# A change to a kernel

A Trainium2 kernel in raw Bass. Each change is traced through the code before it is run; then its result is given, and at the end why.

## The inputs

From the reference program:

~~~python
kernel_name = 'mk_adj_resnorm_d2_adj_r2_2b12ed'
_drawn_inputs = setup_inputs
def setup_inputs(seed: int=0):
    np.random.seed(seed)
    _w = jnp.asarray
    def _rec_inputs():
        import jax
        import jax.numpy as jnp
        _gk = jax.random.key(seed)
        x = -0.000929 + 1 * jax.random.normal(jax.random.fold_in(_gk, 1), (2048, 128), jnp.float32)
        _w = (1.0 + jnp.arange(2048, dtype=jnp.float32)) ** (-0.5)
        _w = _w / _w.mean()
        _pij = jnp.clip(0.000976562 * _w[:, None] * _w[None, :], 0.0, 1.0)
        _a = jax.random.uniform(jax.random.fold_in(_gk, 2), (2048, 2048)) < _pij
        _a = jnp.logical_or(_a, jnp.eye(2048, dtype=bool))
        _af = _a.astype(jnp.float32)
        _af = _af * jax.random.uniform(jax.random.fold_in(_gk, 3), (2048, 2048), jnp.float32, 0.05, 1)
        adj = _af
        return (x, adj)
    x, adj = _rec_inputs()
    def _L0_gnn_setup():
        import jax, jax.numpy as jnp
        import numpy as np
        N = 4096
        D = 128
        key = jax.random.key(seed)
        kx, ka, kw1, kw2 = jax.random.split(key, 4)
        x = jax.random.normal(kx, (N, D), dtype=jnp.float32)
        A = jax.random.uniform(ka, (N, N), dtype=jnp.float32)
        s = 0.05
        W1 = jax.random.normal(kw1, (D, D), dtype=jnp.float32) * s
        b1 = jnp.zeros((D,), dtype=jnp.float32)
        W2 = jax.random.normal(kw2, (D, D), dtype=jnp.float32) * s
        b2 = jnp.zeros((D,), dtype=jnp.float32)
        return {'x': x, 'A': A, 'W1': W1, 'b1': b1, 'W2': W2, 'b2': b2}
    _L0_gnn_all = _L0_gnn_setup()
    _L0_gnn_in = {k: v for k, v in _L0_gnn_all.items() if k in ('W1', 'b1', 'W2', 'b2')}
    del _L0_gnn_all
    def _L1_gnn_setup():
        import jax, jax.numpy as jnp
        import numpy as np
        N = 4096
        F_IN = 128
        FILTERS = 128
        EDGE_PROB = 0.004
        key = jax.random.key(seed)
        k_x, k_a, k_w1, k_w2, k_w3 = jax.random.split(key, 5)
        x = jax.random.normal(k_x, (N, F_IN), dtype=jnp.float32)
        A = (jax.random.uniform(k_a, (N, N)) < EDGE_PROB).astype(jnp.float32)
        scale = 1.0 / np.sqrt(F_IN)
        W1 = jax.random.normal(k_w1, (F_IN, FILTERS), dtype=jnp.float32) * scale
        W2 = jax.random.normal(k_w2, (F_IN, FILTERS), dtype=jnp.float32) * scale
        W3 = jax.random.normal(k_w3, (F_IN, FILTERS), dtype=jnp.float32) * scale
        return {'x': x, 'A': A, 'W1': W1, 'W2': W2, 'W3': W3}
    _L1_gnn_all = _L1_gnn_setup()
    _L1_gnn_in = {k: v for k, v in _L1_gnn_all.items() if k in ('W1', 'W2', 'W3')}
    del _L1_gnn_all
    return {'x': x, 'adj': adj, 'L0_gnn_W1': _L0_gnn_in['W1'], 'L0_gnn_b1': _L0_gnn_in['b1'], 'L0_gnn_W2': _L0_gnn_in['W2'], 'L0_gnn_b2': _L0_gnn_in['b2'], 'L1_gnn_W1': _L1_gnn_in['W1'], 'L1_gnn_W2': _L1_gnn_in['W2'], 'L1_gnn_W3': _L1_gnn_in['W3']}
def setup_inputs(seed=0):
    import zlib
    import numpy as np
    out = dict(_drawn_inputs(seed))
    spreads = {'L0_gnn_b1': (0.0, 0.1), 'L0_gnn_b2': (0.0, 0.1)}
    factors = {}
    for name, (base, spread) in spreads.items():
        noise = np.random.default_rng([zlib.crc32(name.encode()), seed]).standard_normal(out[name].shape)
        drawn = base * np.exp(spread * noise) if base else spread * noise
        out[name] = jnp.asarray(drawn.astype(out[name].dtype))
    for name, factor in factors.items():
        out[name] = (out[name] * factor).astype(out[name].dtype)
    return out
~~~

## The kernel

This version passes the check below.

~~~python
from contextlib import ExitStack
import concourse.bass as bass
from concourse import mybir
P = 128
N = 2048
D = 128
TILES = N // P
CHUNK = 512
CHUNKS = N // CHUNK
TPC = CHUNK // P
HOPS = 5
NORMED = (1, 4)
POST_AT = 2
EPS = 1e-5
F32 = mybir.dt.float32
ALU = mybir.AluOpType
ACT = mybir.ActivationFunctionType
W1, W2, V1, V2, V3, B1, B2 = 0, D, 2 * D, 3 * D, 4 * D, 5 * D, 5 * D + 1
PARAMS = 5 * D + 2
NORM_STEPS = 5
def graph_layers(nc: bass.Bass, a_t, x_t, x_rows, params, out_rows):
    with ExitStack() as ctx:
        def sb(name, shape, dt=F32):
            return ctx.enter_context(nc.sbuf_tensor(name, shape, dt))
        def psum(name, shape, dt=F32):
            return ctx.enter_context(nc.psum_tensor(name, shape, dt))
        def sem(name):
            return ctx.enter_context(nc.semaphore(name))
        adj = sb("adj", [P, CHUNKS, TILES, CHUNK])
        nodes = sb("nodes", [P, TILES, D])
        operand = sb("operand", [P, 2, TILES, D])
        xt = sb("xt", [P, N])
        par = sb("par", [P, PARAMS])
        ident = sb("ident", [P, P])
        chunk_t = sb("chunk_t", [P, CHUNK])
        stats = sb("stats", [P, TPC, 6])
        moments = sb("moments", [P, TPC, 2])
        deviation = sb("deviation", [P, TPC])
        rstd = sb("rstd", [P, TPC])
        sums = psum("sums", [P, CHUNKS, CHUNK])
        turned = psum("turned", [P, TPC, D])
        weighted = psum("weighted", [P, TPC, D])
        adj_in = [sem(f"adj_in{j}") for j in range(CHUNKS)]
        x_t_in = sem("x_t_in")
        x_in = sem("x_in")
        params_in = sem("params_in")
        ident_zero = sem("ident_zero")
        ident_ready = sem("ident_ready")
        chunk_summed = sem("chunk_summed")
        chunk_evacuated = sem("chunk_evacuated")
        post_multiplied = sem("post_multiplied")
        taken_over = sem("taken_over")
        first_multiplied = sem("first_multiplied")
        residual_added = sem("residual_added")
        norm_step = sem("norm_step")
        deviation_ready = sem("deviation_ready")
        out_stored = sem("out_stored")
        block = ctx.enter_context(nc.Block())
        def groups_of(hop, c):
            return operand[:, hop % 2, bass.ts(c, TPC), :]
        @block.sync
        def _(sp):
            sp.dma_start(par[:], params).then_inc(params_in, 16)
            sp.dma_start(xt[:], x_t).then_inc(x_t_in, 16)
            for c in range(CHUNKS):
                for j in range(TILES // TPC):
                    if c >= 1:
                        sp.wait_ge(adj_in[j], 16 * c)
                    sp.dma_start(adj[:, c, j * TPC:(j + 1) * TPC, :],
                                 a_t[c, :, j * TPC:(j + 1) * TPC, :]).then_inc(adj_in[j], 16)
                if c == 0:
                    sp.dma_start(nodes[:], x_rows).then_inc(x_in, 16)
            for c in range(CHUNKS):
                sp.wait_ge(norm_step, (CHUNKS + c + 1) * NORM_STEPS)
                sp.dma_start(out_rows[:, c * TPC:(c + 1) * TPC, :],
                             nodes[:, c * TPC:(c + 1) * TPC, :]).then_inc(out_stored, 16)
            sp.wait_ge(out_stored, 16 * CHUNKS)
        @block.gpsimd
        def _(pool):
            nc.gpsimd.memset(ident[:], 0.0).then_inc(ident_zero, 1)
            pool.wait_ge(ident_zero, 1)
            nc.gpsimd.affine_select(out=ident[:], in_=ident[:], compare_op=ALU.not_equal, fill=1.0, base=0,
                                    pattern=[[-1, P]], channel_multiplier=1).then_inc(ident_ready, 1)
        @block.tensor
        def _(pe):
            def post(hop, c):
                g = hop * CHUNKS + c
                pe.wait_ge(chunk_evacuated, g + 1)
                pe.wait_ge(taken_over, CHUNKS + g)
                for t in range(TPC):
                    tile = chunk_t[:, t * P:(t + 1) * P]
                    if hop in (1, 2, 3):
                        last = nc.tensor.transpose(turned[:, t, :], tile, ident[:])
                    if hop != 1:
                        w = {0: W2, 2: V1, 3: V2, 4: V3}[hop]
                        last = nc.tensor.matmul(weighted[:, t, :], tile, par[:, w:w + D], start=True, stop=True)
                last.then_inc(post_multiplied, 1)
            def chunk(hop, c, before):
                for k in range(TILES):
                    if hop == 0 and k % TPC == 0:
                        pe.wait_ge(adj_in[k // TPC], 16 * c + 16)
                    if isinstance(c, int) and c == 0 and k % TPC == 0:
                        pe.wait_ge(taken_over, hop * CHUNKS + k // TPC + 1)
                    if k == POST_AT and before:
                        post(*before)
                    last = nc.tensor.matmul(sums[:, c, :], operand[:, hop % 2, k, :], adj[:, c, k, :],
                                            start=(k == 0), stop=(k == TILES - 1))
                last.then_inc(chunk_summed, 1)
            pe.wait_ge(params_in, 16)
            pe.wait_ge(x_t_in, 16)
            for g in range(CHUNKS):
                for t in range(TPC):
                    last = nc.tensor.matmul(sums[:, g, t * D:(t + 1) * D], xt[:, (g * TPC + t) * P:(g * TPC + t + 1) * P],
                                            par[:, W1:W1 + D], start=True, stop=True)
                last.then_inc(first_multiplied, 1)
            pe.wait_ge(ident_ready, 1)
            for hop in range(HOPS):
                chunk(hop, 0, (hop - 1, CHUNKS - 1) if hop else None)
                with pe.Fori(1, CHUNKS) as c:
                    chunk(hop, c, (hop, c - 1))
            post(HOPS - 1, CHUNKS - 1)
        @block.scalar
        def _(act):
            def deviations(n):
                act.wait_ge(norm_step, n * NORM_STEPS + 3)
                nc.scalar.activation(deviation[:], moments[:, :, 1], ACT.Sqrt).then_inc(deviation_ready, 1)
            def chunk(hop, c):
                g = hop * CHUNKS + c
                act.wait_ge(chunk_summed, g + 1)
                if hop == 0:
                    nc.scalar.activation(chunk_t[:], sums[:, c, :], ACT.Relu, bias=par[:, B1:B1 + 1]
                                         ).then_inc(chunk_evacuated, 1)
                elif hop == 1:
                    nc.scalar.activation(chunk_t[:], sums[:, c, :], ACT.Relu, bias=par[:, B2:B2 + 1]
                                         ).then_inc(chunk_evacuated, 1)
                    deviations(c)
                else:
                    nc.scalar.activation(chunk_t[:], sums[:, c, :], ACT.Copy).then_inc(chunk_evacuated, 1)
                if hop == HOPS - 1:
                    deviations(CHUNKS + c)
            for hop in range(HOPS):
                with act.Fori(0, CHUNKS) as c:
                    chunk(hop, c)
        @block.vector
        def _(dve):
            def normalise(n, c):
                step = n * NORM_STEPS
                for t in range(TPC):
                    last = nc.vector.bn_stats(stats[:, t, :], nodes[:, bass.ds(c * TPC + t, 1), :])
                last.then_inc(norm_step, 1)
                dve.wait_ge(norm_step, step + 1)
                for t in range(TPC):
                    last = nc.vector.bn_aggr(moments[:, t, :], stats[:, t, :])
                last.then_inc(norm_step, 1)
                dve.wait_ge(norm_step, step + 2)
                nc.vector.tensor_scalar(moments[:, :, 1], moments[:, :, 1], EPS, None, ALU.add).then_inc(norm_step, 1)
                dve.wait_ge(deviation_ready, n + 1)
                nc.vector.reciprocal(rstd[:], deviation[:]).then_inc(norm_step, 1)
                dve.wait_ge(norm_step, step + 4)
                for t in range(TPC):
                    tile = nodes[:, bass.ds(c * TPC + t, 1), :]
                    last = nc.vector.tensor_scalar(tile, tile, moments[:, t, 0:1], rstd[:, t:t + 1],
                                                   ALU.subtract, ALU.mult)
                last.then_inc(norm_step, 1)
            def chunk(hop, c):
                g = hop * CHUNKS + c
                group = nodes[:, bass.ts(c, TPC), :]
                laid = operand[:, (hop + 1) % 2, bass.ts(c, TPC), :]
                dve.wait_ge(post_multiplied, g + 1)
                if hop == 0:
                    nc.vector.tensor_copy(laid, weighted[:]).then_inc(taken_over, 1)
                elif hop == 1:
                    nc.vector.tensor_tensor(group, turned[:], group, ALU.add).then_inc(residual_added, 1)
                    dve.wait_ge(residual_added, c + 1)
                    normalise(c, c)
                    dve.wait_ge(norm_step, (c + 1) * NORM_STEPS)
                    nc.vector.tensor_copy(laid, group).then_inc(taken_over, 1)
                elif hop < HOPS - 1:
                    nc.vector.tensor_copy(laid, turned[:])
                    nc.vector.scalar_tensor_tensor(group, weighted[:], 1.0 / 3.0, group, ALU.mult, ALU.add
                                                   ).then_inc(taken_over, 1)
                else:
                    nc.vector.scalar_tensor_tensor(group, weighted[:], 1.0 / 3.0, group, ALU.mult, ALU.add
                                                   ).then_inc(taken_over, 1)
                    dve.wait_ge(taken_over, CHUNKS + g + 1)
                    normalise(c + CHUNKS, c)
            for g in range(CHUNKS):
                dve.wait_ge(first_multiplied, g + 1)
                nc.vector.tensor_copy(operand[:, 0, g * TPC:(g + 1) * TPC, :], sums[:, g, :]).then_inc(taken_over, 1)
            dve.wait_ge(x_in, 16)
            for hop in range(HOPS):
                if hop in NORMED:
                    for c in range(CHUNKS):
                        chunk(hop, c)
                else:
                    with dve.Fori(0, CHUNKS) as c:
                        chunk(hop, c)
def kernel(x, adj, L0_gnn_W1, L0_gnn_b1, L0_gnn_W2, L0_gnn_b2, L1_gnn_W1, L1_gnn_W2, L1_gnn_W3):
    import numpy as np
    import concourse.bacc as bacc
    from concourse.bass_utils import run_bass_kernel_spmd
    x, adj = np.asarray(x), np.asarray(adj)
    arrays = {
        "a_t": adj.reshape(CHUNKS, CHUNK, TILES, P).transpose(0, 3, 2, 1),
        "x_t": x.T,
        "x_rows": x.reshape(TILES, P, D).transpose(1, 0, 2),
        "params": np.concatenate([np.asarray(L0_gnn_W1), np.asarray(L0_gnn_W2), np.asarray(L1_gnn_W1),
                                  np.asarray(L1_gnn_W2), np.asarray(L1_gnn_W3),
                                  np.asarray(L0_gnn_b1)[:, None], np.asarray(L0_gnn_b2)[:, None]], axis=1),
    }
    arrays = {name: np.ascontiguousarray(a) for name, a in arrays.items()}
    nc = bacc.Bacc("TRN2", target_bir_lowering=False, num_devices=1)
    ins = [nc.dram_tensor(name, a.shape, F32, kind="ExternalInput").ap() for name, a in arrays.items()]
    out_rows = nc.dram_tensor("out_rows", (P, TILES, D), F32, kind="ExternalOutput").ap()
    graph_layers(nc, *ins, out_rows)
    r = run_bass_kernel_spmd(nc, [arrays], core_ids=[0])
    return np.asarray(r.results[0]["out_rows"]).transpose(1, 0, 2).reshape(N, D)
~~~

## The check

Each version is built for the chip and then run in the instruction-level simulator with its race detector on. The run must end, and the outputs must be finite and agree with the reference within bounds. A version can fail by a data race, a semaphore race, a deadlock, NaN or inf, wrong values, a read of memory that it has not written, or a refusal by the build. The simulator fills memory that was never written with NaN and refuses most reads of bytes that still belong to an earlier tile.

## Change 1, to the kernel above

~~~diff
--- before.py
+++ after.py
@@ -8,16 +8,25 @@
 CHUNK = 512
 CHUNKS = N // CHUNK
 TPC = CHUNK // P
+GROUPS = 4
+STREAMED = TILES // GROUPS - 1
+BLOCKS = GROUPS * STREAMED
+RING = 4
 HOPS = 5
 NORMED = (1, 4)
+WEIGHTED = (0, 2, 3, 4)
+TURNED = (1, 2, 3)
 POST_AT = 2
+EVACUATE_AT = RING
+NORM_STEPS = 5
 EPS = 1e-5
+assert BLOCKS % RING == 0 and TPC == GROUPS == CHUNKS
 F32 = mybir.dt.float32
+F32R = mybir.dt.float32r
 ALU = mybir.AluOpType
 ACT = mybir.ActivationFunctionType
 W1, W2, V1, V2, V3, B1, B2 = 0, D, 2 * D, 3 * D, 4 * D, 5 * D, 5 * D + 1
 PARAMS = 5 * D + 2
-NORM_STEPS = 5
 def graph_layers(nc: bass.Bass, a_t, x_t, x_rows, params, out_rows):
     with ExitStack() as ctx:
         def sb(name, shape, dt=F32):
@@ -26,10 +35,14 @@
             return ctx.enter_context(nc.psum_tensor(name, shape, dt))
         def sem(name):
             return ctx.enter_context(nc.semaphore(name))
-        adj = sb("adj", [P, CHUNKS, TILES, CHUNK])
+        adj = sb("adj", [P, CHUNKS, BLOCKS, CHUNK])
+        resident_high = sb("resident_high", [P, CHUNKS, GROUPS, CHUNK], F32R)
+        resident_low = sb("resident_low", [P, CHUNKS, GROUPS, CHUNK], F32R)
+        ring_high = sb("ring_high", [P, RING, CHUNK], F32R)
+        ring_low = sb("ring_low", [P, RING, CHUNK], F32R)
+        operand_high = sb("operand_high", [P, 2, TILES, D], F32R)
+        operand_low = sb("operand_low", [P, 2, TILES, D], F32R)
         nodes = sb("nodes", [P, TILES, D])
-        operand = sb("operand", [P, 2, TILES, D])
-        xt = sb("xt", [P, N])
         par = sb("par", [P, PARAMS])
         ident = sb("ident", [P, P])
         chunk_t = sb("chunk_t", [P, CHUNK])
@@ -37,39 +50,51 @@
         moments = sb("moments", [P, TPC, 2])
         deviation = sb("deviation", [P, TPC])
         rstd = sb("rstd", [P, TPC])
+        xt = nodes[:].rearrange("p t d -> p (t d)")
+        staged = nodes[:].rearrange("p (j t) d -> p j (t d)", j=GROUPS)
         sums = psum("sums", [P, CHUNKS, CHUNK])
         turned = psum("turned", [P, TPC, D])
         weighted = psum("weighted", [P, TPC, D])
-        adj_in = [sem(f"adj_in{j}") for j in range(CHUNKS)]
+        adj_in = [sem(f"adj_in{j}") for j in range(GROUPS)]
         x_t_in = sem("x_t_in")
         x_in = sem("x_in")
         params_in = sem("params_in")
         ident_zero = sem("ident_zero")
         ident_ready = sem("ident_ready")
+        high_ready = sem("high_ready")
+        low_ready = sem("low_ready")
+        block_used = sem("block_used")
+        resident_high_ready = sem("resident_high_ready")
+        resident_low_ready = sem("resident_low_ready")
+        first_multiplied = sem("first_multiplied")
         chunk_summed = sem("chunk_summed")
         chunk_evacuated = sem("chunk_evacuated")
         post_multiplied = sem("post_multiplied")
+        operand_high_ready = sem("operand_high_ready")
         taken_over = sem("taken_over")
-        first_multiplied = sem("first_multiplied")
         residual_added = sem("residual_added")
         norm_step = sem("norm_step")
         deviation_ready = sem("deviation_ready")
         out_stored = sem("out_stored")
         block = ctx.enter_context(nc.Block())
-        def groups_of(hop, c):
-            return operand[:, hop % 2, bass.ts(c, TPC), :]
         @block.sync
         def _(sp):
+            sp.dma_start(xt, x_t).then_inc(x_t_in, 16)
             sp.dma_start(par[:], params).then_inc(params_in, 16)
-            sp.dma_start(xt[:], x_t).then_inc(x_t_in, 16)
             for c in range(CHUNKS):
-                for j in range(TILES // TPC):
+                for j in range(GROUPS):
+                    k = j * (STREAMED + 1)
                     if c >= 1:
-                        sp.wait_ge(adj_in[j], 16 * c)
-                    sp.dma_start(adj[:, c, j * TPC:(j + 1) * TPC, :],
-                                 a_t[c, :, j * TPC:(j + 1) * TPC, :]).then_inc(adj_in[j], 16)
-                if c == 0:
-                    sp.dma_start(nodes[:], x_rows).then_inc(x_in, 16)
+                        sp.wait_ge(adj_in[j], 32 * c)
+                    sp.dma_start(adj[:, c, j * STREAMED:(j + 1) * STREAMED, :],
+                                 a_t[c, :, k:k + STREAMED, :]).then_inc(adj_in[j], 16)
+                    if c == 0 and j == 0:
+                        sp.wait_ge(first_multiplied, CHUNKS)
+                    if c >= 1:
+                        sp.wait_ge(resident_low_ready, (c - 1) * GROUPS + j + 1)
+                    sp.dma_start(staged[:, j, :], a_t[c, :, k + STREAMED, :]).then_inc(adj_in[j], 16)
+            sp.wait_ge(resident_low_ready, CHUNKS * GROUPS)
+            sp.dma_start(nodes[:], x_rows).then_inc(x_in, 16)
             for c in range(CHUNKS):
                 sp.wait_ge(norm_step, (CHUNKS + c + 1) * NORM_STEPS)
                 sp.dma_start(out_rows[:, c * TPC:(c + 1) * TPC, :],
@@ -89,28 +114,45 @@
                 pe.wait_ge(taken_over, CHUNKS + g)
                 for t in range(TPC):
                     tile = chunk_t[:, t * P:(t + 1) * P]
-                    if hop in (1, 2, 3):
+                    if hop in TURNED:
                         last = nc.tensor.transpose(turned[:, t, :], tile, ident[:])
-                    if hop != 1:
+                    if hop in WEIGHTED:
                         w = {0: W2, 2: V1, 3: V2, 4: V3}[hop]
                         last = nc.tensor.matmul(weighted[:, t, :], tile, par[:, w:w + D], start=True, stop=True)
                 last.then_inc(post_multiplied, 1)
             def chunk(hop, c, before):
+                g = hop * CHUNKS + c
                 for k in range(TILES):
-                    if hop == 0 and k % TPC == 0:
-                        pe.wait_ge(adj_in[k // TPC], 16 * c + 16)
-                    if isinstance(c, int) and c == 0 and k % TPC == 0:
-                        pe.wait_ge(taken_over, hop * CHUNKS + k // TPC + 1)
+                    j, i = k // (STREAMED + 1), k % (STREAMED + 1)
+                    if isinstance(c, int) and i == 0:
+                        pe.wait_ge(taken_over, hop * CHUNKS + j + 1)
                     if k == POST_AT and before:
                         post(*before)
-                    last = nc.tensor.matmul(sums[:, c, :], operand[:, hop % 2, k, :], adj[:, c, k, :],
-                                            start=(k == 0), stop=(k == TILES - 1))
+                    y_high, y_low = operand_high[:, hop % 2, k, :], operand_low[:, hop % 2, k, :]
+                    out = sums[:, c, :]
+                    if i < STREAMED:
+                        n = j * STREAMED + i
+                        a_high, a_low = ring_high[:, n % RING, :], ring_low[:, n % RING, :]
+                        pe.wait_ge(high_ready, g * BLOCKS + n + 1)
+                    else:
+                        a_high, a_low = resident_high[:, c, j, :], resident_low[:, c, j, :]
+                        if hop == 0:
+                            pe.wait_ge(resident_high_ready, c * GROUPS + j + 1)
+                    nc.tensor.matmul(out, y_high, a_high, start=(k == 0), stop=False)
+                    nc.tensor.matmul(out, y_low, a_high, start=False, stop=False)
+                    if i < STREAMED:
+                        pe.wait_ge(low_ready, g * BLOCKS + n + 1)
+                    elif hop == 0:
+                        pe.wait_ge(resident_low_ready, c * GROUPS + j + 1)
+                    last = nc.tensor.matmul(out, y_high, a_low, start=False, stop=(k == TILES - 1))
+                    if i < STREAMED:
+                        last.then_inc(block_used, 1)
                 last.then_inc(chunk_summed, 1)
             pe.wait_ge(params_in, 16)
             pe.wait_ge(x_t_in, 16)
             for g in range(CHUNKS):
-                for t in range(TPC):
-                    last = nc.tensor.matmul(sums[:, g, t * D:(t + 1) * D], xt[:, (g * TPC + t) * P:(g * TPC + t + 1) * P],
+                for t in range(g * TPC, (g + 1) * TPC):
+                    last = nc.tensor.matmul(sums[:, g, t % TPC * D:(t % TPC + 1) * D], xt[:, t * P:(t + 1) * P],
                                             par[:, W1:W1 + D], start=True, stop=True)
                 last.then_inc(first_multiplied, 1)
             pe.wait_ge(ident_ready, 1)
@@ -121,80 +163,142 @@
             post(HOPS - 1, CHUNKS - 1)
         @block.scalar
         def _(act):
+            def evacuate(hop, c):
+                act.wait_ge(chunk_summed, hop * CHUNKS + c + 1)
+                if hop <= 1:
+                    b = (B1, B2)[hop]
+                    nc.scalar.activation(chunk_t[:], sums[:, c, :], ACT.Relu, bias=par[:, b:b + 1]
+                                         ).then_inc(chunk_evacuated, 1)
+                else:
+                    nc.scalar.activation(chunk_t[:], sums[:, c, :], ACT.Copy).then_inc(chunk_evacuated, 1)
             def deviations(n):
                 act.wait_ge(norm_step, n * NORM_STEPS + 3)
                 nc.scalar.activation(deviation[:], moments[:, :, 1], ACT.Sqrt).then_inc(deviation_ready, 1)
-            def chunk(hop, c):
+            def operand_tiles(hop, c):
+                if hop == 1:
+                    act.wait_ge(norm_step, (c + 1) * NORM_STEPS)
+                    source = nodes[:, bass.ts(c, TPC), :]
+                else:
+                    act.wait_ge(post_multiplied, hop * CHUNKS + c + 1)
+                    source = weighted[:] if hop == 0 else turned[:]
+                nc.scalar.activation(operand_high[:, (hop + 1) % 2, bass.ts(c, TPC), :], source, ACT.Copy
+                                     ).then_inc(operand_high_ready, 1)
+            def chunk(hop, c, before):
                 g = hop * CHUNKS + c
-                act.wait_ge(chunk_summed, g + 1)
-                if hop == 0:
-                    nc.scalar.activation(chunk_t[:], sums[:, c, :], ACT.Relu, bias=par[:, B1:B1 + 1]
-                                         ).then_inc(chunk_evacuated, 1)
-                elif hop == 1:
-                    nc.scalar.activation(chunk_t[:], sums[:, c, :], ACT.Relu, bias=par[:, B2:B2 + 1]
-                                         ).then_inc(chunk_evacuated, 1)
-                    deviations(c)
-                else:
-                    nc.scalar.activation(chunk_t[:], sums[:, c, :], ACT.Copy).then_inc(chunk_evacuated, 1)
-                if hop == HOPS - 1:
-                    deviations(CHUNKS + c)
+                for n in range(BLOCKS):
+                    if before:
+                        if n == EVACUATE_AT:
+                            evacuate(*before)
+                        if n == 6 and before[0] in (0, 2, 3):
+                            operand_tiles(*before)
+                        if n == 9 and before[0] in NORMED:
+                            deviations(before[1] + (CHUNKS if before[0] == 4 else 0))
+                        if n == 11 and before[0] == 1:
+                            operand_tiles(*before)
+                    j, i = n // STREAMED, n % STREAMED
+                    if hop == 0 and i == 0:
+                        act.wait_ge(adj_in[j], 32 * c + 32)
+                    if before or n >= RING:
+                        act.wait_ge(block_used, g * BLOCKS + n - RING + 1)
+                    nc.scalar.activation(ring_high[:, n % RING, :], adj[:, c, n, :], ACT.Copy).then_inc(high_ready, 1)
+                    if hop == 0 and i == STREAMED - 1:
+                        nc.scalar.activation(resident_high[:, c, j, :], staged[:, j, :], ACT.Copy
+                                             ).then_inc(resident_high_ready, 1)
+            for g in range(CHUNKS):
+                act.wait_ge(first_multiplied, g + 1)
+                nc.scalar.activation(operand_high[:, 0, g * TPC:(g + 1) * TPC, :], sums[:, g, :], ACT.Copy
+                                     ).then_inc(operand_high_ready, 1)
             for hop in range(HOPS):
-                with act.Fori(0, CHUNKS) as c:
-                    chunk(hop, c)
+                chunk(hop, 0, (hop - 1, CHUNKS - 1) if hop else None)
+                with act.Fori(1, CHUNKS) as c:
+                    chunk(hop, c, (hop, c - 1))
+            evacuate(HOPS - 1, CHUNKS - 1)
+            deviations(2 * CHUNKS - 1)
         @block.vector
         def _(dve):
-            def normalise(n, c):
-                step = n * NORM_STEPS
+            def residual(c):
+                group = nodes[:, c * TPC:(c + 1) * TPC, :]
+                dve.wait_ge(post_multiplied, CHUNKS + c + 1)
+                nc.vector.tensor_tensor(group, turned[:], group, ALU.add).then_inc(residual_added, 1)
+            def add_products(hop, c):
+                group = nodes[:, bass.ts(c, TPC), :]
+                dve.wait_ge(post_multiplied, hop * CHUNKS + c + 1)
+                nc.vector.scalar_tensor_tensor(group, weighted[:], 1.0 / 3.0, group, ALU.mult, ALU.add
+                                               ).then_inc(taken_over, 1)
+            def norm_stats(hop, c):
+                n = c if hop == 1 else c + CHUNKS
+                if hop == 1:
+                    dve.wait_ge(residual_added, c + 1)
+                else:
+                    dve.wait_ge(taken_over, (hop + 1) * CHUNKS + c + 1)
                 for t in range(TPC):
-                    last = nc.vector.bn_stats(stats[:, t, :], nodes[:, bass.ds(c * TPC + t, 1), :])
+                    last = nc.vector.bn_stats(stats[:, t, :], nodes[:, c * TPC + t, :])
                 last.then_inc(norm_step, 1)
-                dve.wait_ge(norm_step, step + 1)
+            def norm_moments(hop, c):
+                n = c if hop == 1 else c + CHUNKS
+                dve.wait_ge(norm_step, n * NORM_STEPS + 1)
                 for t in range(TPC):
                     last = nc.vector.bn_aggr(moments[:, t, :], stats[:, t, :])
                 last.then_inc(norm_step, 1)
-                dve.wait_ge(norm_step, step + 2)
+                dve.wait_ge(norm_step, n * NORM_STEPS + 2)
                 nc.vector.tensor_scalar(moments[:, :, 1], moments[:, :, 1], EPS, None, ALU.add).then_inc(norm_step, 1)
+            def norm_apply(hop, c):
+                n = c if hop == 1 else c + CHUNKS
                 dve.wait_ge(deviation_ready, n + 1)
                 nc.vector.reciprocal(rstd[:], deviation[:]).then_inc(norm_step, 1)
-                dve.wait_ge(norm_step, step + 4)
+                dve.wait_ge(norm_step, n * NORM_STEPS + 4)
                 for t in range(TPC):
-                    tile = nodes[:, bass.ds(c * TPC + t, 1), :]
+                    tile = nodes[:, c * TPC + t, :]
                     last = nc.vector.tensor_scalar(tile, tile, moments[:, t, 0:1], rstd[:, t:t + 1],
                                                    ALU.subtract, ALU.mult)
                 last.then_inc(norm_step, 1)
-            def chunk(hop, c):
+            def operand_tiles(hop, c):
+                dve.wait_ge(operand_high_ready, (hop + 1) * CHUNKS + c + 1)
+                high, low = (o[:, (hop + 1) % 2, bass.ts(c, TPC), :] for o in (operand_high, operand_low))
+                source = {0: weighted[:], 1: nodes[:, bass.ts(c, TPC), :]}.get(hop, turned[:])
+                split = nc.vector.tensor_tensor(low, source, high.bitcast(F32), ALU.subtract)
+                if hop < 2:
+                    split.then_inc(taken_over, 1)
+            def post_step(n, hop, c):
+                if hop == 1:
+                    {6: residual, 7: lambda c: norm_stats(1, c), 8: lambda c: norm_moments(1, c),
+                     9: lambda c: norm_apply(1, c), 11: lambda c: operand_tiles(1, c)}.get(n, lambda c: None)(c)
+                elif hop == 4:
+                    {6: add_products, 7: norm_stats, 8: norm_moments, 9: norm_apply}.get(n, lambda h, c: None)(4, c)
+                elif n == 6:
+                    operand_tiles(hop, c)
+                elif n == 7 and hop >= 2:
+                    add_products(hop, c)
+            def chunk(hop, c, before):
                 g = hop * CHUNKS + c
-                group = nodes[:, bass.ts(c, TPC), :]
-                laid = operand[:, (hop + 1) % 2, bass.ts(c, TPC), :]
-                dve.wait_ge(post_multiplied, g + 1)
-                if hop == 0:
-                    nc.vector.tensor_copy(laid, weighted[:]).then_inc(taken_over, 1)
-                elif hop == 1:
-                    nc.vector.tensor_tensor(group, turned[:], group, ALU.add).then_inc(residual_added, 1)
-                    dve.wait_ge(residual_added, c + 1)
-                    normalise(c, c)
-                    dve.wait_ge(norm_step, (c + 1) * NORM_STEPS)
-                    nc.vector.tensor_copy(laid, group).then_inc(taken_over, 1)
-                elif hop < HOPS - 1:
-                    nc.vector.tensor_copy(laid, turned[:])
-                    nc.vector.scalar_tensor_tensor(group, weighted[:], 1.0 / 3.0, group, ALU.mult, ALU.add
-                                                   ).then_inc(taken_over, 1)
+                for n in range(BLOCKS):
+                    if before:
+                        post_step(n, *before)
+                    j, i = n // STREAMED, n % STREAMED
+                    dve.wait_ge(high_ready, g * BLOCKS + n + 1)
+                    nc.vector.tensor_tensor(ring_low[:, n % RING, :], adj[:, c, n, :],
+                                            ring_high[:, n % RING, :].bitcast(F32), ALU.subtract).then_inc(low_ready, 1)
+                    if hop == 0 and i == STREAMED - 1:
+                        dve.wait_ge(resident_high_ready, c * GROUPS + j + 1)
+                        nc.vector.tensor_tensor(resident_low[:, c, j, :], staged[:, j, :],
+                                                resident_high[:, c, j, :].bitcast(F32), ALU.subtract
+                                                ).then_inc(resident_low_ready, 1)
+            for g in range(CHUNKS):
+                dve.wait_ge(operand_high_ready, g + 1)
+                high, low = (o[:, 0, g * TPC:(g + 1) * TPC, :] for o in (operand_high, operand_low))
+                nc.vector.tensor_tensor(low, sums[:, g, :], high.bitcast(F32), ALU.subtract).then_inc(taken_over, 1)
+            for hop in range(HOPS):
+                if hop == 1:
+                    dve.wait_ge(x_in, 16)
+                chunk(hop, 0, (hop - 1, CHUNKS - 1) if hop else None)
+                if hop in NORMED:
+                    for c in range(1, CHUNKS):
+                        chunk(hop, c, (hop, c - 1))
                 else:
-                    nc.vector.scalar_tensor_tensor(group, weighted[:], 1.0 / 3.0, group, ALU.mult, ALU.add
-                                                   ).then_inc(taken_over, 1)
-                    dve.wait_ge(taken_over, CHUNKS + g + 1)
-                    normalise(c + CHUNKS, c)
-            for g in range(CHUNKS):
-                dve.wait_ge(first_multiplied, g + 1)
-                nc.vector.tensor_copy(operand[:, 0, g * TPC:(g + 1) * TPC, :], sums[:, g, :]).then_inc(taken_over, 1)
-            dve.wait_ge(x_in, 16)
-            for hop in range(HOPS):
-                if hop in NORMED:
-                    for c in range(CHUNKS):
-                        chunk(hop, c)
-                else:
-                    with dve.Fori(0, CHUNKS) as c:
-                        chunk(hop, c)
+                    with dve.Fori(1, CHUNKS) as c:
+                        chunk(hop, c, (hop, c - 1))
+            for n in range(BLOCKS):
+                post_step(n, HOPS - 1, CHUNKS - 1)
 def kernel(x, adj, L0_gnn_W1, L0_gnn_b1, L0_gnn_W2, L0_gnn_b2, L1_gnn_W1, L1_gnn_W2, L1_gnn_W3):
     import numpy as np
     import concourse.bacc as bacc
@@ -209,7 +313,7 @@
                                   np.asarray(L0_gnn_b1)[:, None], np.asarray(L0_gnn_b2)[:, None]], axis=1),
     }
     arrays = {name: np.ascontiguousarray(a) for name, a in arrays.items()}
-    nc = bacc.Bacc("TRN2", target_bir_lowering=False, num_devices=1)
+    nc = bacc.Bacc("TRN2", target_bir_lowering=False, num_devices=1, dynamic_dma_scratch_size=1024)
     ins = [nc.dram_tensor(name, a.shape, F32, kind="ExternalInput").ap() for name, a in arrays.items()]
     out_rows = nc.dram_tensor("out_rows", (P, TILES, D), F32, kind="ExternalOutput").ap()
     graph_layers(nc, *ins, out_rows)
~~~

### Trace

**1. The hunks in order.**
- Constants: STREAMED = 16/4 − 1 = 3, BLOCKS = 12, RING = 4, and EVACUATE_AT = 4. The assert holds: 12 % 4 = 0 and the three counts are all 4.
- SBUF: `adj` shrinks to 12 blocks per chunk. `resident_high/low`, `ring_high/low` and `operand_high/low` are new, all F32R. `xt` and `staged` become views of `nodes`.
- Semaphores: high_ready, low_ready, block_used, the resident pair and operand_high_ready are new.
- Sync: two DMAs per (c, j) on `adj_in[j]`. x_rows loads last.
- PE: three matmuls per k, with ring or resident operands.
- ACT: high parts, with evacuation and post work interleaved by n.
- DVE: low parts and post work by n.
- Host: `dynamic_dma_scratch_size=1024`.

**2. Space, in bytes per partition.**
- adj is 4·12·512·4 = 98304, and the residents are 2·32768 = 65536, giving 163840.
- The rings are 2·8192, giving 180224. The operands are 2·16384, giving 212992.
- nodes adds 8192, giving 221184. par adds 2568, ident 512, chunk_t 2048 and the small four 96+32+16+16 = 160, giving 226472.
- The Trainium skill's SBUF page gives 224 KiB active, 229376, less the descriptor scratch. If the argument makes that 1024 per partition, 228352 remains, so 1880 is spare. Padding par and the small tiles costs under 150.
- It fits under that reading of the argument. PSUM has 4+1+1 = 6 of 8 banks.

**3. Does the aliasing of `nodes` expose xt, staged or x_rows to each other?**
xt lands first, and PE reads it after `pe.wait_ge(x_t_in, 16)`. The first staged DMA (c=0, j=0) follows `sp.wait_ge(first_multiplied, CHUNKS)`, and the later ones are issued behind it.
For c=1, j=0 the wait is resident_low_ready ≥ 1. DVE raises that after waiting on resident_high_ready 1, so both readers are finished. For c=3, j=3 the wait is 2·4+3+1 = 12, which is slot (2,3).
x_rows waits for 16. DVE waits x_in before hop 1, and hop 0's post work touches only weighted. The views are separated.

**4. Can `adj_in` be met by the wrong increments?**
Each (c, j) adds 32. ACT waits 32c+32, which needs every increment up to (c, j). Sync waits 32c before the next pair. No wait uses an intermediate value, so the DMA page's warning about sharing a semaphore is not triggered.

**5. Ring reuse.**
Block n of chunk g waits block_used ≥ 12g+n−3.
- g=0: n=0..3 skip it, and n=4 waits 1.
- g=1: n=0 waits 9, so block 8 (slot 0) of the old chunk is used. n=3 waits 12.
- g=19: n=11 waits 236, exactly block 7.

The increment is on the third matmul, after both halves are read. DVE overwrites ring_low only after high_ready, which follows that wait. ACT overwriting ring_high is also behind DVE's read, since PE waited low_ready before the third matmul. One engine raises each counter, so no count is ambiguous.

**6. Does the interleaving deadlock around post?**
In chunk g, ACT emits n=0..3, then at n=4 waits chunk_summed ≥ g, which PE reaches from the previous chunk alone. PE does k=0,1, then post(g−1), which waits chunk_evacuated ≥ g and taken_over ≥ 4+(g−1). The latter is the post work of g−2, done in DVE's preceding chunk.
ACT n=4,5 need block_used 12g+1 and 12g+2, which are k=0 and k=1, before post. At n=6 ACT waits post_multiplied ≥ g, and DVE n=6 follows operand_high_ready. All of these advance.

**7. The tightest case: hop 2, c=0, before=(1,3), g=8.**
PE at k=12 waits taken_over ≥ 12, which DVE raises only at n=11. By then PE has used blocks 0..8, so block_used is 96+9.
- DVE n=6 residual, n=7 stats (norm_step 16), n=8 aggr and epsilon (18).
- ACT n=9 deviations waits 3·5+3 = 18. DVE n=9 applies, giving 20.
- ACT blocks 9, 10 and 11 need block_used 96+6, +7 and +8, all met. At n=11 it waits norm_step 20 and writes the high tiles.
- DVE n=11 writes low, and taken_over becomes 12.

No cycle here. For hops 3 and 4 the raise is at n=7, before block 9 is needed.

**8. Do the remaining counters agree?**
operand_high_ready: 4 initial, then one per chunk of hops 0–3, and DVE waits 4(hop+1)+c+1. taken_over: DVE's split raises it for hops 0 and 1, and add_products for 2, 3 and 4, once per chunk.
In hops 2 and 3 the unsignalled split precedes add_products on the same FIFO Vector queue, and the increment comes from the later instruction. Hop 4 stats wait 20+c+1, which is 4+16+c+1. The final deviations(7) and DVE's tail match 8·5 = 40 for the last store.

**9. PSUM banks and WAR.**
ACT copies weighted or turned before operand_high_ready, and DVE then reads the same bank, so they never overlap. PE's next post waits taken_over. At the start, ACT may read sums[g+1] while DVE reads sums[g]: different banks.
Evacuating sums[c] overlaps PE writing bank c+1. chunk_t is rewritten after chunk_summed, which is behind the earlier post in PE's order. operand half (hop+1)%2 was last read in hop−1, and all of its chunks are summed by then.

**10. Values and operand rules.**
Each product is high·high + low·high + high·low. The dropped low·low term is second order. start is only on k=0's first matmul and stop on the last. Both matmul operands are F32R.
The subtractions use at most one PSUM input, and SBUF operands start at partition 0. k = 4j+i maps to adj block 3j+i or to resident j, and the DMA slices a_t[k:k+3] and a_t[k+3] agree. Residents are written for every c in hop 0 before later hops read them.
Does `tensor_tensor(low, sums[:, g, :], high…)` accept [P,512] with [P,4,128]? The passing tensor_copy mixed these shapes, but whether activation and tensor_tensor do too is not shown. The element counts agree at 512. The Trainium skill does not say how the builder checks this.

**11. Weighing.**
No printed line yields a race, cycle or unwritten read. The remaining risks are at build: 1880 bytes of room, F32R rules and the mixed shapes. The riskiest access is the staged view over `nodes`, closed by `sp.wait_ge(resident_low_ready, (c - 1) * GROUPS + j + 1)` and the final wait for 16. The forecast is a pass.

Verdict before the run: it passes the check (chance of passing: 80 in 100).

### Result

The version passed the check.

## Why change 1 passed

A near version deadlocked:

~~~text
DeadlockException: Deadlock detected!
simulate(): machine quiescent with 33 timeline(s) still parked — deadlock:
  core 0 I-116: parked on SemWait { wait: SyncWait { sync_type: semaphore, id: 122, ant_name: Some("norm_step"), wait_mode: sem_ge_imm, wait_value: Some(30), wait_reg: None }, receive_overhead_ns: 0 }
  core 0 I-1246: parked on SemWait { wait: SyncWait { sync_type: semaphore, id: 120, ant_name: Some("products_added"), wait_mode: sem_ge_reg, wait_value: None, wait_reg: Some("PE_tmp_1243") }, receive_overhead_ns: 29 }
[cut]
~~~

From that version to this one:

~~~diff
--- before.py
+++ after.py
@@ -73,5 +73,4 @@
         operand_high_ready = sem("operand_high_ready")
         taken_over = sem("taken_over")
-        products_added = sem("products_added")
         residual_added = sem("residual_added")
         norm_step = sem("norm_step")
@@ -114,6 +113,4 @@
                 pe.wait_ge(chunk_evacuated, g + 1)
                 pe.wait_ge(taken_over, CHUNKS + g)
-                if hop in (3, 4):
-                    pe.wait_ge(products_added, (hop - 3) * CHUNKS + c + CHUNKS)
                 for t in range(TPC):
                     tile = chunk_t[:, t * P:(t + 1) * P]
@@ -227,6 +224,6 @@
                 group = nodes[:, bass.ts(c, TPC), :]
                 dve.wait_ge(post_multiplied, hop * CHUNKS + c + 1)
-                added = nc.vector.scalar_tensor_tensor(group, weighted[:], 1.0 / 3.0, group, ALU.mult, ALU.add)
-                added.then_inc(taken_over if hop == HOPS - 1 else products_added, 1)
+                nc.vector.scalar_tensor_tensor(group, weighted[:], 1.0 / 3.0, group, ALU.mult, ALU.add
+                                               ).then_inc(taken_over, 1)
             def norm_stats(hop, c):
                 n = c if hop == 1 else c + CHUNKS
@@ -260,5 +257,7 @@
                 high, low = (o[:, (hop + 1) % 2, bass.ts(c, TPC), :] for o in (operand_high, operand_low))
                 source = {0: weighted[:], 1: nodes[:, bass.ts(c, TPC), :]}.get(hop, turned[:])
-                nc.vector.tensor_tensor(low, source, high.bitcast(F32), ALU.subtract).then_inc(taken_over, 1)
+                split = nc.vector.tensor_tensor(low, source, high.bitcast(F32), ALU.subtract)
+                if hop < 2:
+                    split.then_inc(taken_over, 1)
             def post_step(n, hop, c):
                 if hop == 1:
@@ -269,5 +268,5 @@
                 elif n == 6:
                     operand_tiles(hop, c)
-                elif n == 9 and hop >= 2:
+                elif n == 7 and hop >= 2:
                     add_products(hop, c)
             def chunk(hop, c, before):
~~~

The easiest place to break is the release of `turned` and `weighted` to the next `post`. PE's `post` has the gate `pe.wait_ge(taken_over, CHUNKS + g)`, so `taken_over` must rise exactly once per chunk; here it rises no earlier than the last reader. In hops 0 and 1 the split raises it. In hops 2 and 3 `add_products` raises it, after the unsignalled split in the same Vector queue. In hop 4 `add_products` raises it alone. At hop 4, c=1 (g=17), PE waits for 21: 4 initial, 16 from hops 0 to 3, and one from hop 4's chunk 0.

The near version gated `weighted` by a second counter. Hops 2 and 3 raised `products_added` to 8, but in hop 4 `added.then_inc(taken_over if hop == HOPS - 1 else products_added, 1)` went elsewhere. Its wait, `(hop - 3) * CHUNKS + c + CHUNKS`, asks 8 at c=0 and 9 at c=1, which nothing supplies.

The message fits: I-1246 is parked on `products_added` with a PE register value, likely that c=1 wait inside the loop. `norm_step` 30 is the store wait for c=1, so 25 for c=0 was met. The rule comes from the code's counts; the message shows the stop.

On a chip. No chip run of this version is shown, and a pass in the simulator leaves that open.

The trace in hindsight. The forecast was right. Step 8 decided it: it counted who raises `taken_over` in each hop and noted that the later Vector instruction carries the increment in hops 2 and 3. The near run failed on a missing increment of just this kind.

Step 6 is too broad: "DVE n=6 follows operand_high_ready" holds after hops 0, 2 and 3 only. After hop 1 DVE runs `residual` and after hop 4 `add_products`, both of which wait on `post_multiplied`. The same step's "At n=6 ACT waits post_multiplied ≥ g" is limited in the same way, by `before[0] in (0, 2, 3)`. Step 7 traces hop 1 properly, so the conclusion stands. Recounted, 226472 bytes, 236, 12 and 40 hold.

The pass settles, for the builder and simulator, the doubts over space, F32R operands and the mixed [P,512] and [P,4,128] shapes.

To carry over. When a change moves a buffer's release between counters, tabulate for each hop which instruction raises which semaphore. Then compare the total with the wait at the last hop's second chunk, where a hop-dependent increment can stop feeding it.
